# A change to a kernel

A Trainium2 kernel in Tile for eight cores. Each change is traced through the code before it is run; then its result is given, and at the end why.

## The inputs

From the reference program:

~~~python
kernel_name = 'mk_macaron_d2_jaxref_r8_c2bab6'
~~~

The reference program's inputs, by name, type and shape, before any split over the cores:

~~~text
L0_attn_x: bfloat16 [4, 1024, 128]
L0_attn_qkv_w: bfloat16 [384, 128]
L0_attn_qkv_b: bfloat16 [384]
L0_attn_proj_w: bfloat16 [128, 128]
L0_attn_proj_b: bfloat16 [128]
L0_ffn_W_r: bfloat16 [128, 128]
L0_ffn_W_k: bfloat16 [128, 128]
L0_ffn_W_v: bfloat16 [128, 128]
L0_ffn_mu_r: bfloat16 [128]
L0_ffn_mu_k: bfloat16 [128]
L1_attn_Wq: bfloat16 [128, 128]
L1_attn_bq: bfloat16 [128]
L1_attn_Wk: bfloat16 [128, 128]
L1_attn_bk: bfloat16 [128]
L1_attn_Wv: bfloat16 [128, 128]
L1_attn_bv: bfloat16 [128]
L1_attn_Wo: bfloat16 [128, 128]
L1_attn_bo: bfloat16 [128]
L1_ffn_norm_scale: bfloat16 [128]
L1_ffn_w_router: bfloat16 [8, 128]
L1_ffn_w_up: bfloat16 [8, 512, 128]
L1_ffn_w_down: bfloat16 [8, 128, 256]
~~~

## The kernel

This version passes the check below. Parts that the changes do not touch are left out, as marked.

~~~python
import contextlib
import numpy as np
import ml_dtypes
import concourse.bass as bass
import concourse.tile as tile
from concourse import mybir
F32 = mybir.dt.float32
BF = mybir.dt.bfloat16
ALU = mybir.AluOpType
ACTF = mybir.ActivationFunctionType
AX = mybir.AxisListType
NT = 4
H = 16
E = 8
SCALE = 8 ** -0.5
# ... lines 16 to 18 left out
def _consts():
# ... lines 20 to 25 left out
    ident = np.eye(128, dtype=np.float32)
# ... lines 27 to 30 left out
    colm = ((ch // 8) % 4)[:, None] == np.arange(4)[None, :]
# ... lines 32 to 38 left out
    c1 = np.concatenate([ident, rot], 1).astype(bf)
    c2 = np.concatenate([bd, bd16, causal, negm, negm, negm, negm], 1).astype(bf)
    sel = np.zeros((8, 8, 128), np.float32)
    for e in range(8):
        sel[e, e, :] = 1
    c_f = np.concatenate([colm, hm], 1).astype(np.float32)
# ... lines 45 to 50 left out
    return cs.astype(bf), c1, c2, sel.astype(bf), c_f, core
def kernel(tc, ins, outs):
    nc = tc.nc
    out = outs[0]
    V, S, G, T = nc.vector, nc.scalar, nc.gpsimd, nc.tensor
    cs_np, c1_np, c2_np, sel_np, cf_np, core_np = _consts()
    cs_d = nc.inline_tensor(cs_np, name="ropetab")
    c1_d = nc.inline_tensor(c1_np, name="c1tab")
    c2_d = nc.inline_tensor(c2_np, name="c2tab")
    sel_d = nc.inline_tensor(sel_np, name="seltab")
# ... lines 61 to 63 left out
    with st:
        P1 = st.enter_context(tc.sbuf_pool(name="persist", bufs=1))
        W = st.enter_context(tc.sbuf_pool(name="work", bufs=2))
        PP = st.enter_context(tc.sbuf_pool(name="probs", bufs=4))
        SC = st.enter_context(tc.psum_pool(name="sc", bufs=2))
        AC = st.enter_context(tc.psum_pool(name="acc", bufs=1))
# ... lines 70 to 72 left out
        def bank(shape, dt=F32):
            return BG.tile(shape, dt, name="bgt", tag="bgt")
        def sb(shape, dt, name, tag=None):
            return W.tile(shape, dt, name=name, tag=tag or name)
        x_in = ins["L0_attn_x"]
        pid = nc.sync.partition_id()
        half = pid % 2
        x2d = x_in[0, :, :]
        xo = P1.tile([128, NT, 128], BF, name="xo")
        xp = P1.tile([128, NT, 128], BF, name="xp")
        c1 = P1.tile([128, 256], BF, name="c1")
        c2 = P1.tile([128, 144 + 144 + 128 + 512], BF, name="c2")
        sel = P1.tile([8, 8, 128], BF, name="sel")
        cf = P1.tile([128, 20], F32, name="cf")
        ident, rotm = c1[:, 0:128], c1[:, 128:256]
        bdm, bd16, causal, negm = c2[:, 0:144], c2[0:16, 144:288], c2[:, 288:416], c2[:, 416:928]
        colm, hmf = cf[:, 0:4], cf[:, 4:20]
        def wload(name, n, eng):
            t = P1.tile([128, n, 128], BF, name="wl_" + name)
            src = ins[name]
            if len(src.shape) == 3:
                eng.dma_start(out=t[:], in_=src[:, :, :].rearrange("e (n p) c -> p (e n) c", p=128))
# ... lines 95 to 142 stand in the diff
        ecst = P1.tile([128, 8], F32, name="ecst")
        V.memset(ecst[:], float(np.e))
        xoT = P1.tile([128, 513], BF, name="xoT")
        xpT = P1.tile([128, 513], BF, name="xpT")
        kS = [P1.tile([128, 1024], BF, name=f"kS{j}") for j in range(4)]
        V1 = P1.tile([128, 8, 16, 9], BF, name="V1")
        lks = [P1.tile([128, 512], BF, name=f"lks{j}") for j in range(4)]
# ... lines 150 to 163 stand in the diff
        p = bank([128, 3, 128], BF)
        T.transpose(p[:, 1, :], wk_l[:, 0, :], ident)
        T.transpose(p[:, 0, :], wr_l[:, 0, :], ident)
        T.transpose(p[:, 2, :], wv_l[:, 0, :], ident)
        S.activation(fw[:, 2, :], p[:, 1, :], ACTF.Copy, scale=mu_k)
        S.activation(fw[:, 3, :], p[:, 1, :], ACTF.Copy, scale=omu[:, 1:2])
# ... lines 170 to 175 stand in the diff
            mv = sb([128, n, 2], F32, "mv", "mv" + tag)
            for t, a in enumerate(aps):
                V.bn_stats(s6[:, t, :], a)
                V.bn_aggr(mv[:, t, :], s6[:, t, :])
            return mv
        def rstd(mv, n, tag):
            ve = sb([128, n], F32, "ve", "ve" + tag)
            rs = sb([128, n], F32, "rs", "rs" + tag)
# ... lines 184 to 217 stand in the diff
            y = sb([128, n, 128], F32, "y", "y" + tag)
            V.scalar_tensor_tensor(y[:], th[:], 1.0, vp[:], op0=ALU.add, op1=ALU.mult)
            V.scalar_tensor_tensor(x_out, y[:], 0.25, x_res, op0=ALU.mult, op1=ALU.add)
        def vcopy(d, s):
            V.tensor_copy(d, s)
# ... lines 223 to 228 stand in the diff
            T.matmul(p[:, 3, :], qkv_l[:, 1, :], rotm, start=True, stop=True)
            T.matmul(p[:, 0, :], qkv_l[:, 0, :], ident, start=True, stop=True)
            T.matmul(p[:, 1, :], qkv_l[:, 0, :], rotm, start=True, stop=True)
            S.copy(aw[:, 0:4, :], p[:])
# ... lines 233 to 333 stand in the diff
            for c in range(2):
                T.matmul(sps[c][:], qbd[:], kT[:, c * 512:(c + 1) * 512], start=True, stop=True)
# ... lines 336 to 348 stand in the diff
            am = sb([16, 16, 9], F32, "am")
            V.tensor_tensor(am[:], ah[:], bd16.rearrange("p (h d) -> p h d", d=9), op=ALU.mult)
            den = sb([16, 2], F32, "den")
            V.tensor_reduce(den[:, 0:1], am[:, :, 8], axis=AX.X, op=ALU.add)
# ... lines 353 to 362 stand in the diff
            T.matmul(xr[:], ident[:, 127:128], x1p[:, 3, :], start=False, stop=True)
            s6 = sb([1, 6], F32, "hs6")
            mv = sb([1, 2], F32, "hmv")
            V.bn_stats(s6[:], xr[:])
            V.bn_aggr(mv[:], s6[:])
            rs = sb([1, 2], F32, "hrs")
            V.tensor_scalar(rs[:, 0:1], mv[:, 1:2], 1e-5, None, op0=ALU.add)
            G.tensor_tensor(rs[:, 1:2], rs[:, 0:1], nhalf[0:1, 0:1], op=ALU.pow)
            xnr = sb([1, 128], BF, "xnr")
# ... lines 372 to 377 stand in the diff
        upT = P1.tile([128, 8, 4, 128], BF, name="upT")
        dnT = P1.tile([128, 8, 2, 128], BF, name="dnT")
        rtT = P1.tile([128, 8], BF, name="rtT")
# ... lines 381 to 404 stand in the diff
            V.tensor_copy(lw[:], p[:])
        def moe_bufs(i):
            xnT = P1.tile([128, 512], BF, name=f"mxnT{i}")
# ... lines 408 to 414 stand in the diff
            ve = sb([128, 2, n], F32, "mve", "mve" + tag)
            rs = sb([128, 2, n], F32, "mrs", "mrs" + tag)
            V.tensor_scalar(ve[:, 0, :], mv[:, :, 1], 1.0 + 1e-6, 1e-11, op0=ALU.mult, op1=ALU.add)
            G.tensor_tensor(rs[:, 0, :], ve[:, 0, :], nhalf[:, 0:n], op=ALU.pow)
# ... lines 419 to 429 stand in the diff
            sc = sb([128, n, 8], F32, "sc_s", "sc" + tag)
            V.tensor_copy(sc[:], rp[:])
            mx = sb([128, n, 8], F32, "mx", "mx" + tag)
            for t in range(n):
                V.max(mx[:, t, :], sc[:, t, :])
            w = sb([128, 5, n], F32, "wts", "wts" + tag)
            V.tensor_tensor(w[:, 0, :], mx[:, :, 1], mx[:, :, 0], op=ALU.subtract)
            G.tensor_tensor(w[:, 1, :], ecst[:, 0:n], w[:, 0, :], op=ALU.pow)
            V.tensor_scalar(w[:, 2, :], w[:, 1, :], 2.0, 2.0, op0=ALU.mult, op1=ALU.add)
            V.reciprocal(w[:, 3, :], w[:, 2, :])
            V.tensor_tensor(w[:, 4, :], w[:, 3, :], w[:, 1, :], op=ALU.mult)
            dw = sb([128, n], F32, "dw", "dw" + tag)
            V.tensor_tensor(dw[:], w[:, 3, :], w[:, 4, :], op=ALU.subtract)
            cb = sb([128, n, 8], F32, "cb", "cb" + tag)
            comb = sb([128, n, 8], BF, "comb", "comb" + tag)
            for t in range(n):
# ... lines 446 to 457 stand in the diff
                    cbc = sb([128, N], BF, "cbc", "cbc" + tag)
                    S.copy(cbc[:], bc[:])
                    V.tensor_tensor(xs[:, e, c0:c0 + N], xnT[:, c0:c0 + N], cbc[:], op=ALU.mult)
                else:
                    V.tensor_tensor(xs[:, e, c0:c0 + N], xnT[:, c0:c0 + N], bc[:], op=ALU.mult)
            ab = sb([128, 2, n], F32, "ab", "ab" + tag)
            V.tensor_scalar(ab[:, 0, :], rs[:, 1, :], 0.5, 1.0, op0=ALU.mult, op1=ALU.add)
# ... lines 465 to 470 stand in the diff
            c0, N = t0 * 128, n * 128
            nb = 2 if n <= 2 else 1
            acc = AC.tile([128, n, 128], F32, name="macc", tag="acc")
            first = True
            for e in range(E):
                for b0 in range(0, 2, nb):
                    k = unit_no[0]
                    unit_no[0] += 1
                    if k % 3 < 2:
                        ps = SC.tile([128, 2, 512], F32, name="ps", tag="ps")
                        gp, upp = ps[:, 0, 0:nb * N], ps[:, 1, 0:nb * N]
                    else:
                        g_, u_ = bank([128, nb * N]), bank([128, nb * N])
                        gp, upp = g_[:], u_[:]
                    for b in range(nb):
                        T.matmul(gp[:, b * N:(b + 1) * N], upT[:, e, 2 + b0 + b, :], xnT[:, c0:c0 + N], start=True, stop=True)
                    for b in range(nb):
                        T.matmul(upp[:, b * N:(b + 1) * N], upT[:, e, b0 + b, :], xs[:, e, c0:c0 + N], start=True, stop=True)
                    sg = W.tile([128, nb * N], BF, name="sg", tag="sg" + tag)
                    S.activation(sg[:], gp, ACTF.Silu)
                    hh = W.tile([128, nb, N], BF, name="hh", tag="hh" + tag)
                    V.tensor_tensor(hh[:].rearrange("p b n -> p (b n)"), sg[:], upp, op=ALU.mult)
                    for b in range(nb):
                        for t in range(n):
# ... lines 495 to 536 stand in the diff
        lnT([x4[:, 3, :]], [(0, 1, lT[:, 384:512])], "l1", vcopy)
        lq = P1.tile([128, 512], BF, name="lq")
        lk = P1.tile([128, 512], BF, name="lk")
        lkt = P1.tile([128, 4, 128], BF, name="lkt")
        G.memset(lv[:, :, :, 8], 1.0)
        for j in range(4):
            G.memset(lks[j][:], 0.0)
# ... lines 544 to 555 stand in the diff
            T.matmul(p[:], lw[:, i, :], lT[:], start=True, stop=True)
            sp_last = S.activation(dst[:], p[:], ACTF.Softplus, bias=b)
        st_s = P1.tile([128, 4, 144], BF, name="st_s")
        for c in (4, 1, 2, 3):
            p = bank([128, 144])
            for t in range(c):
                T.matmul(p[:], lkt[:, t, :], lv[:, t, :, :], start=(t == 0), stop=(t == c - 1))
            V.tensor_tensor(st_s[:, c - 1, :], p[:], bdm, op=ALU.mult)
        stall = P1.tile([128, 8, 144], BF, name="stall")
        with tc.collective(replica_groups=[list(range(8))], shared_outs=[stall[:]], sems=1) as cc:
            (recv,) = cc.sems
            inc = cc.remote_dma_broadcast_einops(stall[:], st_s[:, 3, :], remote_sem=recv, repeat="R p f -> S p R f")
            cc.wait_inc(recv, inc, acquire=[stall[:]])
        lqm = P1.tile([128, NT, 4, 128], BF, name="lqm")
        for j in range(4):
            V.tensor_copy(lks[j][32 * j:32 * j + 32, :], lk[32 * j:32 * j + 32, :])
        for m in range(4):
            V.tensor_scalar(lqm[:, :, m, :], lq[:].rearrange("p (t q) -> p t q", q=128), colm[:, m:m + 1], None, op0=ALU.mult)
# ... lines 574 to 582 stand in the diff
                on_act = pr == 1
                for s in range(2):
                    T.matmul(ps[:, s, :], lks[2 * pr + s][:, t * 128:(t + 1) * 128], lqm[:, t, :, :], start=True, stop=not on_act)
                    if on_act:
                        T.matmul(ps[:, s, :], ident, negm, start=False, stop=True)
                dst = ams[t][:, 2 * pr:2 * pr + 2, :, :]
                if on_act:
                    S.activation(dst.rearrange("p s m q -> p (s m q)"), ps[:].rearrange("p s q -> p (s q)"), ACTF.Relu)
                else:
                    V.tensor_tensor(dst.rearrange("p s m q -> p (s m) q"), ps[:].rearrange("p s (m q) -> p (s m) q", q=128), causal.unsqueeze(1).to_broadcast([128, 8, 128]), op=ALU.mult)
        def lin_pair(t0):
            acc = AC.tile([128, 2, 16, 9], F32, name="acc", tag="acc")
            first = True
            for i in range(2):
                t = t0 + i
                if t > 0:
                    T.matmul(acc[:, i, :, :].rearrange("p h d -> p (h d)"), lq[:, t * 128:(t + 1) * 128], st_s[:, t - 1, :], start=first, stop=False, skip_group_check=True)
                    first = False
                for h in range(H):
                    T.matmul(acc[:, i, h, :], ams[t][:, h // 4, h % 4, :], lv[:, t, h, :], start=first, stop=False, skip_group_check=True)
                    first = False
            for i in range(2):
                t = t0 + i
                T.matmul(acc[:, i, :, :].rearrange("p h d -> p (h d)"), lq[:, t * 128:(t + 1) * 128], sprev[:], start=False, stop=True, skip_group_check=True)
            heads_out(acc, 2, lw[:, 3, :], rows[:, 2, :], x4[:, t0:t0 + 2, :], x5[:, t0:t0 + 2, :], "2")
        lin_scores(0)
        lin_scores(1)
        V.tensor_tensor(stw[:], stall[:], core[:, 8:16].unsqueeze(2).to_broadcast([128, 8, 144]), op=ALU.mult)
        V.tensor_reduce(sprev[:], stw[:].rearrange("p r f -> p f r"), axis=AX.X, op=ALU.add)
# ... lines 612 to 614 left out
        moe_prep(mb2, x5, 0, 2, "q2", True)
        lin_pair(2)
        with tc.issue_after(sp_last.ins):
            S.activation(dmo[:, 2:3], lq[:, 0:1], ACTF.Silu)
        evs = []
        for g in range(2):
            t0 = 2 * g
            if g == 1:
                moe_prep(mb2, x5, t0, 2, "q2", True)
            moe_main(mb2, x6b[:, t0:t0 + 2, :], t0, 2, "q2")
            every = P1.tile([128, 8, 256], BF, name=f"every{g}")
            with tc.collective(replica_groups=[list(range(8))], shared_outs=[every[:]], sems=1) as cc:
                (recv,) = cc.sems
                inc = cc.remote_dma_broadcast_einops(every[:], x6b[:, t0:t0 + 2, :].rearrange("p t c -> p (t c)"), remote_sem=recv, repeat="R p f -> S p R f")
                cc.wait_inc(recv, inc, acquire=[every[:]])
            evs.append(every)
            o2 = out[:, :, :].flatten_outer_dims().rearrange("(r t p) c -> p r t c", p=128, t=NT)
            for r in range(8):
                (nc.sync if r % 2 else nc.scalar).dma_start(out=o2[:, r, t0:t0 + 2, :], in_=every[:, r, :].rearrange("p (t c) -> p t c", c=128))
~~~

## The check

Each version is built for the chip and then run in the instruction-level simulator with its race detector on. The run must end, and the outputs must be finite and agree with the reference within bounds. A version can fail by a data race, a semaphore race, a deadlock, NaN or inf, wrong values, a read of memory that it has not written, or a refusal by the build. The simulator fills memory that was never written with NaN and refuses most reads of bytes that still belong to an earlier tile. Tile gives a tile its slot at its first write; tiles of one tag take their slots in the order in which the code first writes them, while other ready work may be reordered; a deadlock over slots is found when the kernel is built.

## Change 1, to the kernel above

~~~diff
--- before.py
+++ after.py
@@ -95,48 +95,51 @@
             else:
                 eng.dma_start(out=t[:], in_=src[:, :].rearrange("(n p) c -> p n c", p=128))
             return t
+        def row(t, name, eng, sl=None):
+            src = ins[name]
+            eng.dma_start(out=t, in_=(src[:] if sl is None else src[sl]).rearrange("(a c) -> a c", a=1))
         nc.sync.dma_start(out=xo[:], in_=x2d[bass.ds(half * 512, 512), :].rearrange("(t p) c -> p t c", p=128))
         nc.sync.dma_start(out=xp[:], in_=x2d[bass.ds((1 - half) * 512, 512), :].rearrange("(t p) c -> p t c", p=128))
         nc.scalar.dma_start(out=c1[:], in_=c1_d[:, :])
-        vecA = P1.tile([5, 128], BF, name="vecA")
+        vecA = P1.tile([2, 128], BF, name="vecA")
         vecB = P1.tile([3, 128], BF, name="vecB")
-        def vrow(t, name, r, eng, n=1):
-            src = ins[name]
-            eng.dma_start(out=t[r:r + n, :], in_=src[:].rearrange("(n c) -> n c", n=n))
-        vrow(vecA, "L0_ffn_mu_r", 0, nc.scalar)
-        vrow(vecA, "L0_ffn_mu_k", 1, nc.scalar)
-        vrow(vecA, "L0_attn_qkv_b", 2, nc.gpsimd, 3)
+        row(vecA[0:1, :], "L0_ffn_mu_r", nc.scalar)
+        row(vecA[1:2, :], "L0_ffn_mu_k", nc.scalar)
         wk_l = wload("L0_ffn_W_k", 1, nc.scalar)
         wr_l = wload("L0_ffn_W_r", 1, nc.scalar)
         wv_l = wload("L0_ffn_W_v", 1, nc.scalar)
         core = P1.tile([128, 16], F32, name="core")
         nc.sync.dma_start(out=core[:], in_=core_d[bass.ds(pid, 1), :, :].rearrange("a p c -> (a p) c"))
         qkv_l = wload("L0_attn_qkv_w", 3, nc.scalar)
+        qb = P1.tile([1, 3, 128], BF, name="qb")
+        row(qb[:].rearrange("p a c -> p (a c)"), "L0_attn_qkv_b", nc.sync)
         cso = P1.tile([128, 2, 512], BF, name="cso")
         csp = P1.tile([128, 2, 512], BF, name="csp")
         nc.sync.dma_start(out=cso[:], in_=cs_d[bass.ds(half, 1), :, :, :].rearrange("a p k t -> (a p) k t"))
         nc.sync.dma_start(out=cf[:], in_=cf_d[:, :])
+        nc.sync.dma_start(out=csp[:], in_=cs_d[bass.ds(1 - half, 1), :, :, :].rearrange("a p k t -> (a p) k t"))
         pw_l = wload("L0_attn_proj_w", 1, nc.sync)
-        nc.sync.dma_start(out=csp[:], in_=cs_d[bass.ds(1 - half, 1), :, :, :].rearrange("a p k t -> (a p) k t"))
         rows = P1.tile([1, 4, 128], BF, name="rows")
         for i, nm in enumerate(("L0_attn_proj_b", "L1_attn_bv", "L1_attn_bo", "L1_attn_bk")):
-            nc.sync.dma_start(out=rows[:, i, :], in_=ins[nm][:].rearrange("(a c) -> a c", a=1))
-        vrow(vecB, "L1_attn_bq", 0, nc.sync)
-        vrow(vecB, "L1_attn_bk", 1, nc.sync)
-        vrow(vecB, "L1_ffn_norm_scale", 2, nc.sync)
+            row(rows[:, i, :], nm, nc.sync)
+        for i, nm in enumerate(("L1_attn_bq", "L1_attn_bk", "L1_ffn_norm_scale")):
+            row(vecB[i:i + 1, :], nm, nc.sync)
         nc.sync.dma_start(out=c2[:], in_=c2_d[:, :])
-        nc.sync.dma_start(out=sel[:], in_=sel_d[:, :, :])
         rt_l = P1.tile([8, 128], BF, name="rt_l")
         nc.sync.dma_start(out=rt_l[:], in_=ins["L1_ffn_w_router"][:, :])
+        up_l = wload("L1_ffn_w_up", 32, nc.sync)
         dn_l = P1.tile([128, 8, 256], BF, name="dn_l")
         nc.sync.dma_start(out=dn_l[:], in_=ins["L1_ffn_w_down"][:, :, :].rearrange("e p h -> p e h"))
-        up_l = wload("L1_ffn_w_up", 32, nc.sync)
+        nc.sync.dma_start(out=sel[:], in_=sel_d[:, :, :])
         l1_l = {n: wload("L1_attn_" + n, 1, nc.sync) for n in ("Wq", "Wk", "Wv", "Wo")}
-        dmy = P1.tile([128, 8], BF, name="dmy")
+        dmy = P1.tile([128, 128], BF, name="dmy")
         dmo = P1.tile([128, 8], BF, name="dmo")
         V.memset(dmy[:], 0.0)
         S.activation(dmo[:, 0:1], dmy[:, 0:1], ACTF.Exp)
-        ones = P1.tile([16, 128], BF, name="ones")
+        p = bank([128, 128])
+        for i in range(36):
+            T.matmul(p[:], dmy[:], dmy[:], start=True, stop=True)
+        ones = P1.tile([16, 256], BF, name="ones")
         V.memset(ones[:], 1.0)
         nhalf = P1.tile([128, 16], F32, name="nhalf")
         V.memset(nhalf[:], -0.5)
@@ -150,14 +153,12 @@
         lv = P1.tile([128, 4, 16, 9], BF, name="lv")
         G.memset(V1[:, :, :, 8], 1.0)
         for j in range(4):
-            V.memset(kS[j][:], 0.0)
-        vT = P1.tile([128, 8], F32, name="vT")
-        vTb = P1.tile([128, 8], BF, name="vTb")
-        p = bank([128, 5], BF)
-        T.transpose(p[:], vecA[:], ident[0:5, 0:5])
-        V.tensor_copy(vT[:, 0:5], p[:])
-        S.copy(vTb[:, 0:5], p[:])
-        mu_r, mu_k, bq0, bk0, bq0r, bk0r = (vT[:, i:i + 1] for i in (0, 1, 2, 3, 5, 6))
+            (V if j < 3 else G).memset(kS[j][:], 0.0)
+        vT = P1.tile([128, 2], F32, name="vT")
+        p = bank([128, 2], BF)
+        T.transpose(p[:], vecA[:], ident[0:2, 0:2])
+        V.tensor_copy(vT[:], p[:])
+        mu_r, mu_k = (vT[:, i:i + 1] for i in (0, 1))
         omu = P1.tile([128, 2], F32, name="omu")
         V.tensor_scalar(omu[:], vT[:, 0:2], -1.0, 1.0, op0=ALU.mult, op1=ALU.add)
         fw = P1.tile([128, 5, 128], BF, name="fw")
@@ -170,6 +171,9 @@
         S.activation(fw[:, 0, :], p[:, 0, :], ACTF.Copy, scale=mu_r)
         S.activation(fw[:, 1, :], p[:, 0, :], ACTF.Copy, scale=omu[:, 0:1])
         S.copy(fw[:, 4, :], p[:, 2, :])
+        def run(g):
+            for _ in g:
+                pass
         def ln_stats(aps, tag):
             n = len(aps)
             s6 = sb([128, n, 6], F32, "s6", "s6" + tag)
@@ -184,34 +188,45 @@
             V.tensor_scalar(ve[:], mv[:, :, 1], 1e-5, None, op0=ALU.add)
             G.tensor_tensor(rs[:], ve[:], nhalf[:, 0:n], op=ALU.pow)
             return rs
-        def lnT(aps, dsts, tag, evac):
+        def lnT_g(aps, dsts, tag, evac):
             n = len(aps)
             mv = ln_stats(aps, tag)
             rs = rstd(mv, n, tag)
             xn = sb([128, n, 128], BF, "xn", "xn" + tag)
+            for t in range(n):
+                V.tensor_scalar(xn[:, t, :], aps[t], mv[:, t, 0:1], rs[:, t:t + 1], op0=ALU.subtract, op1=ALU.mult)
+            yield 1 + n
             p = bank([128, n, 128], BF)
             for t in range(n):
-                V.tensor_scalar(xn[:, t, :], aps[t], mv[:, t, 0:1], rs[:, t:t + 1], op0=ALU.subtract, op1=ALU.mult)
                 T.transpose(p[:, t, :], xn[:, t, :], ident)
             for t0, m, d in dsts:
                 evac(d, p[:, t0:t0 + m, :].rearrange("p n c -> p (n c)"))
-        def ffn(xT, c0, n, x_res, x_out, tag):
+            yield 1
+        def lnT(*a):
+            run(lnT_g(*a))
+        def ffn_g(xT, c0, n, x_res, x_out, tag, act):
             N = n * 128
             cur = xT[:, 1 + c0:1 + c0 + N]
             prv = xT[:, c0:c0 + N]
             kp = bank([128, N])
             T.matmul(kp[:], fw[:, 2, :], cur, start=True, stop=False)
             T.matmul(kp[:], fw[:, 3, :], prv, start=False, stop=True)
+            ka = sb([128, N], BF, "ka", "ka" + tag)
+            kr = sb([128, N], BF, "kr", "kr" + tag)
+            if act:
+                S.activation(kr[:], kp[:], ACTF.Relu)
+            else:
+                V.tensor_scalar(kr[:], kp[:], 0.0, None, op0=ALU.max)
+            V.tensor_tensor(ka[:], kr[:], kr[:], op=ALU.mult)
+            if n > 1:
+                yield 1
             rp = bank([128, n, 128])
             for t in range(n):
                 T.matmul(rp[:, t, :], cur[:, t * 128:(t + 1) * 128], fw[:, 0, :], start=True, stop=False)
                 T.matmul(rp[:, t, :], prv[:, t * 128:(t + 1) * 128], fw[:, 1, :], start=False, stop=True)
-            ka = sb([128, N], BF, "ka", "ka" + tag)
-            kr = sb([128, N], BF, "kr", "kr" + tag)
-            V.tensor_scalar(kr[:], kp[:], 0.0, None, op0=ALU.max)
-            V.tensor_tensor(ka[:], kr[:], kr[:], op=ALU.mult)
             th = sb([128, n, 128], BF, "th", "th" + tag)
             S.activation(th[:], rp[:], ACTF.Tanh, scale=0.5)
+            yield 1
             vp = bank([128, n, 128])
             for t in range(n):
                 T.matmul(vp[:, t, :], ka[:, t * 128:(t + 1) * 128], fw[:, 4, :], start=True, stop=True)
@@ -223,6 +238,7 @@
         def scopy(d, s):
             S.copy(d, s)
         aw = P1.tile([128, 6, 128], BF, name="aw")
+        brow = P1.tile([1, 4, 128], BF, name="brow")
         def qkv_weights():
             p = bank([128, 4, 128])
             T.matmul(p[:, 2, :], qkv_l[:, 1, :], ident, start=True, stop=True)
@@ -233,101 +249,100 @@
             p = bank([128, 128], BF)
             T.transpose(p[:], qkv_l[:, 2, :], ident)
             S.copy(aw[:, 4, :], p[:])
-            p = bank([128, 2])
-            T.matmul(p[:], rotm, vTb[:, 2:4], start=True, stop=True)
-            V.tensor_copy(vT[:, 5:7], p[:])
+            src = qb[:, 0:2, :]
+            dst = brow[:].rearrange("p (w r) c -> p w r c", r=2)
+            G.tensor_copy(dst[:, :, 0, :], src)
+            s2 = src.rearrange("p w (i two) -> p w i two", two=2)
+            d2 = dst[:, :, 1, :].rearrange("p w (i two) -> p w i two", two=2)
+            G.tensor_scalar(d2[:, :, :, 0], s2[:, :, :, 1], -1.0, None, op0=ALU.mult)
+            G.tensor_copy(d2[:, :, :, 1], s2[:, :, :, 0])
         pbias = P1.tile([1, 128], BF, name="pbias")
-        def proj_weights():
-            p = bank([128, 128], BF)
-            T.transpose(p[:], pw_l[:, 0, :], ident)
-            V.tensor_copy(aw[:, 5, :], p[:])
-            p = bank([1, 128])
-            T.matmul(p[:], vTb[:, 4:5], aw[:, 5, :], start=True, stop=False)
-            T.matmul(p[:], ones[0:1, 0:1], rows[:, 0, :], start=False, stop=True)
-            V.tensor_copy(pbias[:], p[:])
         x1 = P1.tile([128, NT, 128], F32, name="x1")
         x1p = P1.tile([128, NT, 128], BF, name="x1p")
         aoT = P1.tile([128, 512], BF, name="aoT")
         apT = P1.tile([128, 512], BF, name="apT")
         kT = P1.tile([128, 1024], BF, name="kT")
-        qT = P1.tile([128, 512], BF, name="qT")
         Qm = P1.tile([128, NT, 4, 128], BF, name="Qm")
-        def rope(dst, wi, xT, tab, b, br, N, tag=""):
-            a = bank([128, N])
-            T.matmul(a[:], aw[:, wi, :], xT, start=True, stop=True)
-            r = bank([128, N])
-            T.matmul(r[:], aw[:, wi + 1, :], xT, start=True, stop=True)
-            t1 = sb([128, N], BF, "t1", f"t1{tag}_{N}")
-            t2 = sb([128, N], BF, "t2", f"t2{tag}_{N}")
-            V.scalar_tensor_tensor(t1[:], a[:], b, tab[:, 0, :], op0=ALU.add, op1=ALU.mult)
-            V.scalar_tensor_tensor(t2[:], r[:], br, tab[:, 1, :], op0=ALU.add, op1=ALU.mult)
-            V.tensor_tensor(dst, t1[:], t2[:], op=ALU.add)
-        def unit_pre(own, t0, evac):
+        def proj_rope(ws, xT, tab, N, tag):
+            k = len(ws)
+            a = bank([128, k, 2, N])
+            for i, w in enumerate(ws):
+                for r in range(2):
+                    T.matmul(a[:, i, r, :], aw[:, w + r, :], xT, start=True, stop=False)
+                    T.matmul(a[:, i, r, :], brow[:, w + r, :], ones[0:1, 0:N], start=False, stop=True)
+            t = sb([128, k, 2, N], BF, "rt", "rt" + tag)
+            V.tensor_tensor(t[:], a[:], tab.unsqueeze(1).to_broadcast([128, k, 2, N]), op=ALU.mult)
+            return t
+        def qmask(t0, n, q):
+            for m in range(4):
+                V.tensor_scalar(Qm[:, t0:t0 + n, m, :], q, colm[:, m:m + 1], None, op0=ALU.mult)
+        def pre_g(own, t0, n, tag, evac, act):
             xT, xr, x1_, aT, tab = (xoT, xo, x1, aoT, cso) if own else (xpT, xp, x1p, apT, csp)
-            tag = "u"
-            n = 2
             c0, N = t0 * 128, n * 128
             kb = t0 + (0 if own else 4)
-            ffn(xT, c0, n, xr[:, t0:t0 + n, :], x1_[:, t0:t0 + n, :], tag)
-            lnT([x1_[:, t0 + i, :] for i in range(n)], [(0, n, aT[:, c0:c0 + N])], tag, evac)
-            rope(kT[:, kb * 128:kb * 128 + N], 2, aT[:, c0:c0 + N], tab[:, :, c0:c0 + N], bk0, bk0r, N)
+            kc = slice(kb * 128, kb * 128 + N)
+            yield from ffn_g(xT, c0, n, xr[:, t0:t0 + n, :], x1_[:, t0:t0 + n, :], tag, act)
+            yield from lnT_g([x1_[:, t0 + i, :] for i in range(n)], [(0, n, aT[:, c0:c0 + N])], tag, evac)
+            xa = aT[:, c0:c0 + N]
+            tb = tab[:, :, c0:c0 + N]
+            if own and n == 1:
+                t = proj_rope([2, 0], xa, tb, N, tag)
+                q = sb([128, N], BF, "q", "q" + tag)
+                V.tensor_tensor(kT[:, kc], t[:, 0, 0, :], t[:, 0, 1, :], op=ALU.add)
+                V.tensor_tensor(q[:], t[:, 1, 0, :], t[:, 1, 1, :], op=ALU.add)
+            else:
+                t = proj_rope([2], xa, tb, N, tag)
+                V.tensor_tensor(kT[:, kc], t[:, 0, 0, :], t[:, 0, 1, :], op=ALU.add)
             for j in range(4):
-                eng = V if own else G
-                eng.tensor_copy(kS[j][32 * j:32 * j + 32, kb * 128:kb * 128 + N], kT[32 * j:32 * j + 32, kb * 128:kb * 128 + N])
-            if own:
-                rope(qT[:, c0:c0 + N], 0, aT[:, c0:c0 + N], tab[:, :, c0:c0 + N], bq0, bq0r, N)
-                for m in range(4):
-                    V.tensor_scalar(Qm[:, t0:t0 + n, m, :], qT[:, c0:c0 + N].rearrange("p (t q) -> p t q", q=128), colm[:, m:m + 1], None, op0=ALU.mult)
+                sl = slice(32 * j, 32 * j + 32)
+                if act:
+                    (S.copy if j < 2 else G.tensor_copy)(kS[j][sl, kc], kT[sl, kc])
+                else:
+                    (V if own else G).tensor_copy(kS[j][sl, kc], kT[sl, kc])
+            if own and n == 1:
+                qmask(t0, n, q[:].unsqueeze(1))
+            yield 1
             vp = bank([128, n, 128])
             for t in range(n):
                 T.matmul(vp[:, t, :], aT[:, c0 + t * 128:c0 + (t + 1) * 128], aw[:, 4, :], start=True, stop=True)
             evac(V1[:, kb:kb + n, :, 0:8], vp[:].rearrange("p t (h d) -> p t h d", d=8))
+            yield 1
+            if own and n > 1:
+                t = proj_rope([0], xa, tb, N, tag)
+                q = sb([128, N], BF, "q", "q" + tag)
+                V.tensor_tensor(q[:], t[:, 0, 0, :], t[:, 0, 1, :], op=ALU.add)
+                qmask(t0, n, q[:].rearrange("p (t q) -> p t q", q=128))
+                yield 1
         x2 = P1.tile([128, NT, 128], F32, name="x2")
         x3 = P1.tile([128, NT, 128], F32, name="x3")
         x4 = P1.tile([128, NT, 128], F32, name="x4")
         x2T = P1.tile([128, 513], BF, name="x2T")
-        last_exp = [None]
-        def att_start(qts):
-            acc = AC.tile([128, len(qts), 16, 9], F32, name="acc", tag="acc")
-            return [acc, True]
-        def att_units(stt, qts, kbs):
-            acc = stt[0]
-            for kb in kbs:
-                for qi, qt in enumerate(qts):
-                    for pr in range(2):
-                        ps = SC.tile([128, 2, 512], F32, name="ps", tag="ps")
-                        for s in range(2):
-                            T.matmul(ps[:, s, :], kS[2 * pr + s][:, kb * 128:(kb + 1) * 128], Qm[:, qt, :, :], start=True, stop=True)
-                        pt = PP.tile([128, 2, 4, 128], BF, name="pt")
-                        i = S.activation(pt[:].rearrange("p s m q -> p (s m q)"), ps[:].rearrange("p s q -> p (s q)"), ACTF.Exp, scale=SCALE)
-                        last_exp[0] = i
-                        for s in range(2):
-                            for m in range(4):
-                                h = (2 * pr + s) * 4 + m
-                                T.matmul(acc[:, qi, h, :], pt[:, s, m, :], V1[:, kb, h, :], start=stt[1], stop=(kb == 7), skip_group_check=True)
-                                stt[1] = False
-        def heads_out(acc, n, wo, bias_row, x_res, x_out, tag):
+        def heads_out_g(acc, n, wo, bias_row, x_res, x_out, tag):
             rec = sb([128, n, 16], F32, "rec", "rec" + tag)
             V.reciprocal(rec[:], acc[:, :, :, 8])
             at = sb([128, n, 16, 8], BF, "at", "at" + tag)
             V.tensor_tensor(at[:], acc[:, :, :, 0:8], rec[:].unsqueeze(3).to_broadcast([128, n, 16, 8]), op=ALU.mult)
+            yield 1
             p = bank([128, n, 128], BF)
             for t in range(n):
                 T.transpose(p[:, t, :], at[:, t, :, :].rearrange("p h d -> p (h d)"), ident)
             atT = sb([128, n, 128], BF, "atT", "atT" + tag)
             V.tensor_copy(atT[:], p[:])
+            yield 1
             yp = bank([128, n, 128])
             for t in range(n):
                 T.matmul(yp[:, t, :], atT[:, t, :], wo, start=True, stop=False)
-                T.matmul(yp[:, t, :], ones[0:1, :], bias_row, start=False, stop=True)
+                T.matmul(yp[:, t, :], ones[0:1, 0:128], bias_row, start=False, stop=True)
             V.tensor_tensor(x_out, yp[:], x_res, op=ALU.add)
-        def halo_query(dst):
-            qh = sb([128, 1], BF, "qh")
-            rope(qh[:], 0, apT[:, 511:512], csp[:, :, 511:512], bq0, bq0r, 1)
+        def heads_out(*a):
+            run(heads_out_g(*a))
+        def halo_g(dst):
+            t = proj_rope([0], apT[:, 511:512], csp[:, :, 511:512], 1, "h")
             qhf = sb([128, 1], F32, "qhf")
-            V.tensor_copy(qhf[:], qh[:])
+            V.tensor_tensor(qhf[:], t[:, 0, 0, :], t[:, 0, 1, :], op=ALU.add)
             qbd = sb([128, 16], BF, "qbd")
             V.tensor_scalar(qbd[:], hmf, qhf[:], None, op0=ALU.mult)
+            yield 2
             ph = sb([16, 1024], BF, "ph")
             hm = sb([16, 4], F32, "hmx")
             sps = [bank([16, 512]) for _ in range(2)]
@@ -336,13 +351,16 @@
                 V.reduce_max(hm[:, c:c + 1], sps[c][:], axis=AX.X)
             V.tensor_tensor(hm[:, 2:3], hm[:, 0:1], hm[:, 1:2], op=ALU.max)
             V.tensor_scalar(hm[:, 3:4], hm[:, 2:3], -SCALE, None, op0=ALU.mult)
+            yield 2
             for c in range(2):
                 S.activation(ph[:, c * 512:(c + 1) * 512], sps[c][:], ACTF.Exp, scale=SCALE, bias=hm[:, 3:4])
+            yield 2
             pp = bank([128, 8, 16], BF)
             for kb in range(8):
                 T.transpose(pp[:, kb, :], ph[:, kb * 128:(kb + 1) * 128], ident[0:16, 0:16])
             pht = sb([128, 8, 16], BF, "pht")
             V.tensor_copy(pht[:], pp[:])
+            yield 1
             ah = bank([16, 16, 9])
             for kb in range(8):
                 T.matmul(ah[:], pht[:, kb, :], V1[:, kb, :, :], start=(kb == 0), stop=(kb == 7))
@@ -353,10 +371,12 @@
             V.reciprocal(den[:, 1:2], den[:, 0:1])
             amn = sb([16, 16, 8], BF, "amn")
             V.tensor_scalar(amn[:], am[:, :, 0:8], den[:, 1:2], None, op0=ALU.mult)
+            yield 2
             ap_ = bank([128, 1])
             T.matmul(ap_[:], amn[:].rearrange("p h d -> p (h d)"), ones[:, 0:1], start=True, stop=True)
             ahT = sb([128, 1], BF, "ahT")
             V.tensor_copy(ahT[:], ap_[:])
+            yield 1
             xr = bank([1, 128])
             T.matmul(xr[:], ahT[:], aw[:, 5, :], start=True, stop=False)
             T.matmul(xr[:], ones[0:1, 0:1], pbias[:], start=False, stop=False)
@@ -372,6 +392,7 @@
             V.tensor_scalar(xnr[:], xr[:], mv[:, 0:1], rs[:, 1:2], op0=ALU.subtract, op1=ALU.mult)
             hfb = sb([1, 1], BF, "hfb")
             V.tensor_copy(hfb[:], core[0:1, 0:1])
+            yield 3
             hp = bank([128, 1])
             T.matmul(hp[:], xnr[:], hfb[:], start=True, stop=True)
             V.tensor_copy(dst, hp[:])
@@ -381,24 +402,38 @@
         vT2 = P1.tile([128, 3], F32, name="vT2")
         bq1, bk1, nscale = (vT2[:, i:i + 1] for i in range(3))
         lw = P1.tile([128, 4, 128], BF, name="lw")
-        def late_weights():
-            p = bank([128, 3], BF)
-            T.transpose(p[:], vecB[:], ident[0:3, 0:3])
-            V.tensor_copy(vT2[:], p[:])
-            p = bank([128, 8], BF)
-            T.transpose(p[:], rt_l[:], ident[0:8, 0:8])
-            V.tensor_scalar(rtT[:], p[:], nscale, None, op0=ALU.mult)
+        def weights_g():
+            p = bank([128, 130], BF)
+            T.transpose(p[:, 0:128], pw_l[:, 0, :], ident)
+            T.transpose(p[:, 128:129], qb[:, 2, :], ident[0:1, 0:1])
+            V.tensor_copy(aw[:, 5, :], p[:, 0:128])
+            bvc = sb([128, 1], BF, "bvc")
+            V.tensor_copy(bvc[:], p[:, 128:129])
+            yield 1
+            p = bank([1, 128])
+            T.matmul(p[:], bvc[:], aw[:, 5, :], start=True, stop=False)
+            T.matmul(p[:], ones[0:1, 0:1], rows[:, 0, :], start=False, stop=True)
+            V.tensor_copy(pbias[:], p[:])
+            yield 1
+            p = bank([128, 12], BF)
+            T.transpose(p[:, 0:8], rt_l[:], ident[0:8, 0:8])
+            T.transpose(p[:, 8:11], vecB[:], ident[0:3, 0:3])
+            V.tensor_copy(vT2[:], p[:, 8:11])
+            V.tensor_scalar(rtT[:], p[:, 0:8], nscale, None, op0=ALU.mult)
+            yield 1
+            for e in range(8):
+                p = bank([128, 4, 128], BF)
+                for i in range(4):
+                    T.transpose(p[:, i, :], up_l[:, e * 4 + i, :], ident)
+                V.tensor_scalar(upT[:, e, :, :], p[:], nscale, None, op0=ALU.mult)
+                yield 1
             for e2 in range(4):
-                p = bank([128, 8, 128], BF)
-                for i in range(8):
-                    T.transpose(p[:, i, :], up_l[:, e2 * 8 + i, :], ident)
-                V.tensor_scalar(upT[:, 2 * e2:2 * e2 + 2, :, :], p[:].rearrange("p (e b) c -> p e b c", b=4), nscale, None, op0=ALU.mult)
-            for e4 in range(2):
-                p = bank([128, 8, 128], BF)
-                for i in range(8):
-                    e, b = e4 * 4 + i // 2, i % 2
+                p = bank([128, 4, 128], BF)
+                for i in range(4):
+                    e, b = e2 * 2 + i // 2, i % 2
                     T.transpose(p[:, i, :], dn_l[:, e, b * 128:(b + 1) * 128], ident)
-                V.tensor_copy(dnT[:, e4 * 4:e4 * 4 + 4, :, :], p[:].rearrange("p (e b) c -> p e b c", b=2))
+                V.tensor_copy(dnT[:, e2 * 2:e2 * 2 + 2, :, :], p[:].rearrange("p (e b) c -> p e b c", b=2))
+                yield 1
             p = bank([128, 4, 128], BF)
             for i, n in enumerate(("Wq", "Wk", "Wv", "Wo")):
                 T.transpose(p[:, i, :], l1_l[n][:, 0, :], ident)
@@ -408,7 +443,7 @@
             xs = P1.tile([128, 8, 512], BF, name=f"mxs{i}")
             xsk = P1.tile([128, NT, 128], F32, name=f"mxsk{i}")
             return xnT, xs, xsk
-        def moe_prep(mb, x_in, t0, n, tag, split):
+        def moe_prep_g(mb, x_in, t0, n, tag, split):
             xnT, xs, xsk = mb
             c0, N = t0 * 128, n * 128
             mv = ln_stats([x_in[:, t0 + i, :] for i in range(n)], tag)
@@ -419,11 +454,14 @@
             V.tensor_scalar(ve[:, 1, :], mv[:, :, 1], 1e-5, None, op0=ALU.add)
             G.tensor_tensor(rs[:, 1, :], ve[:, 1, :], nhalf[:, 0:n], op=ALU.pow)
             xn = sb([128, n, 128], BF, "mxn", "mxn" + tag)
+            for t in range(n):
+                V.tensor_scalar(xn[:, t, :], x_in[:, t0 + t, :], mv[:, t, 0:1], rs[:, 0, t:t + 1], op0=ALU.subtract, op1=ALU.mult)
+            yield 4
             p = bank([128, n, 128], BF)
             for t in range(n):
-                V.tensor_scalar(xn[:, t, :], x_in[:, t0 + t, :], mv[:, t, 0:1], rs[:, 0, t:t + 1], op0=ALU.subtract, op1=ALU.mult)
                 T.transpose(p[:, t, :], xn[:, t, :], ident)
             V.tensor_copy(xnT[:, c0:c0 + N], p[:].rearrange("p n c -> p (n c)"))
+            yield 1
             rp = bank([128, n, 8])
             for t in range(n):
                 T.matmul(rp[:, t, :], xnT[:, c0 + t * 128:c0 + (t + 1) * 128], rtT[:], start=True, stop=True)
@@ -446,12 +484,15 @@
                 V.tensor_scalar(cb[:, t, :], sc[:, t, :], mx[:, t, 0:1], dw[:, t:t + 1], op0=ALU.is_equal, op1=ALU.mult)
                 V.tensor_scalar(cb[:, t, :], cb[:, t, :], w[:, 4, t:t + 1], None, op0=ALU.add)
                 V.scalar_tensor_tensor(comb[:, t, :], sc[:, t, :], mx[:, t, 1:2], cb[:, t, :], op0=ALU.is_ge, op1=ALU.mult)
+            yield 4
             p = bank([8, n, 128], BF)
             for t in range(n):
                 T.transpose(p[:, t, :], comb[:, t, :], ident)
             cT = sb([8, N], BF, "cT", "cT" + tag)
             V.tensor_copy(cT[:], p[:].rearrange("p n c -> p (n c)"))
             for e in range(E):
+                if e % 2 == 0:
+                    yield 1
                 bc = bank([128, N])
                 T.matmul(bc[:], sel[:, e, :], cT[:], start=True, stop=True)
                 if split:
@@ -465,6 +506,8 @@
             V.scalar_tensor_tensor(ab[:, 1, :], rs[:, 1, :], -0.5, mv[:, :, 0], op0=ALU.mult, op1=ALU.mult)
             for t in range(n):
                 V.tensor_scalar(xsk[:, t0 + t, :], x_in[:, t0 + t, :], ab[:, 0, t:t + 1], ab[:, 1, t:t + 1], op0=ALU.mult, op1=ALU.add)
+        def moe_prep(*a):
+            run(moe_prep_g(*a))
         unit_no = [0]
         def moe_main(mb, x_out, t0, n, tag):
             xnT, xs, xsk = mb
@@ -495,42 +538,102 @@
                             T.matmul(acc[:, t, :], hh[:, b, t * 128:(t + 1) * 128], dnT[:, e, b0 + b, :], start=first, stop=(e == E - 1), skip_group_check=True)
                             first = False
             V.tensor_tensor(x_out, acc[:], xsk[:, t0:t0 + n, :], op=ALU.add)
-        lnT([xo[:, 0, :], xo[:, 1, :], xp[:, 3, :]], [(0, 2, xoT[:, 1:257]), (2, 1, xpT[:, 385:513])], "i", scopy)
+        lnT([xo[:, 0, :], xp[:, 3, :]], [(0, 1, xoT[:, 1:129]), (1, 1, xpT[:, 385:513])], "i2", scopy)
         V.tensor_scalar(xoT[:, 0:1], xpT[:, 512:513], core[:, 0:1], None, op0=ALU.mult)
         qkv_weights()
-        unit_pre(True, 0, scopy)
-        lnT([xo[:, 2, :], xo[:, 3, :]], [(0, 2, xoT[:, 257:513])], "i", scopy)
+        run(pre_g(True, 0, 1, "u1", scopy, True))
+        lnT([xo[:, 1, :]], [(0, 1, xoT[:, 129:257])], "i1", scopy)
+        run(pre_g(True, 1, 1, "u1", scopy, True))
+        lnT([xo[:, 2, :], xo[:, 3, :]], [(0, 2, xoT[:, 257:513])], "i2", scopy)
         V.tensor_scalar(xpT[:, 0:1], xoT[:, 512:513], core[:, 1:2], None, op0=ALU.mult)
-        unit_pre(True, 2, vcopy)
-        s01 = att_start([0, 1])
-        att_units(s01, [0, 1], [0, 1, 2, 3])
-        lnT([xp[:, 0, :], xp[:, 1, :], xp[:, 2, :]], [(0, 3, xpT[:, 1:385])], "i", vcopy)
-        unit_pre(False, 0, vcopy)
-        unit_pre(False, 2, vcopy)
-        proj_weights()
-        att_units(s01, [0, 1], [4, 5, 6, 7])
-        heads_out(s01[0], 2, aw[:, 5, :], pbias[:], x1[:, 0:2, :], x2[:, 0:2, :], "2")
-        s2 = att_start([2])
-        att_units(s2, [2], range(8))
-        heads_out(s2[0], 1, aw[:, 5, :], pbias[:], x1[:, 2:3, :], x2[:, 2:3, :], "1")
-        s3 = att_start([3])
-        att_units(s3, [3], range(8))
-        heads_out(s3[0], 1, aw[:, 5, :], pbias[:], x1[:, 3:4, :], x2[:, 3:4, :], "1")
-        late_weights()
-        halo_query(x2T[:, 0:1])
+        gB = pre_g(True, 2, 2, "u2", vcopy, False)
         mb1 = moe_bufs(1)
-        def mid(t0, n):
+        def mid_g(t0, n):
             tag = f"m{n}"
-            lnT([x2[:, t0 + i, :] for i in range(n)], [(0, n, x2T[:, 1 + t0 * 128:1 + (t0 + n) * 128])], tag, vcopy)
-            ffn(x2T, t0 * 128, n, x2[:, t0:t0 + n, :], x3[:, t0:t0 + n, :], tag)
-            moe_prep(mb1, x3, t0, n, tag, False)
-        mid(0, 2)
-        mid(2, 1)
-        with tc.issue_after(last_exp[0].ins):
+            yield from lnT_g([x2[:, t0 + i, :] for i in range(n)], [(0, n, x2T[:, 1 + t0 * 128:1 + (t0 + n) * 128])], tag, vcopy)
+            yield from ffn_g(x2T, t0 * 128, n, x2[:, t0:t0 + n, :], x3[:, t0:t0 + n, :], tag, False)
+            yield from moe_prep_g(mb1, x3, t0, n, tag, False)
+        def other_g():
+            yield from lnT_g([xp[:, 0, :], xp[:, 1, :], xp[:, 2, :]], [(0, 3, xpT[:, 1:385])], "o3", vcopy)
+            yield from pre_g(False, 0, 2, "u2", vcopy, False)
+            yield from pre_g(False, 2, 2, "u2", vcopy, False)
+        def wh_g():
+            yield from weights_g()
+            yield 1
+            yield from halo_g(x2T[:, 0:1])
+        class Group:
+            def __init__(self, qts):
+                self.qts, self.acc, self.left = qts, None, 16 * len(qts)
+        g01, g2, g3 = Group([0, 1]), Group([2]), Group([3])
+        units = [(g01, 0, 0, 0), (g01, 0, 0, 1)]
+        units += [(g01, qi, kb, pr) for kb, qi in ((1, 0), (0, 1), (1, 1)) for pr in range(2)]
+        units += [(g01, qi, kb, pr) for kb in range(2, 8) for qi in range(2) for pr in range(2)]
+        units += [(g, 0, kb, pr) for g in (g2, g3) for kb in range(8) for pr in range(2)]
+        streams = []
+        last_exp = None
+        def finish_group_g(g):
+            t0, n = g.qts[0], len(g.qts)
+            yield from heads_out_g(g.acc, n, aw[:, 5, :], pbias[:], x1[:, t0:t0 + n, :], x2[:, t0:t0 + n, :], f"{n}")
+            if t0 < 3:
+                yield 1
+                yield from mid_g(t0, n)
+        def u_scores(u):
+            g, qi, kb, pr = u
+            ps = SC.tile([128, 2, 512], F32, name="ps", tag="ps")
+            for s in range(2):
+                T.matmul(ps[:, s, :], kS[2 * pr + s][:, kb * 128:(kb + 1) * 128], Qm[:, g.qts[qi], :, :], start=True, stop=True)
+            return ps
+        def u_exp(u, ps):
+            pt = PP.tile([128, 2, 4, 128], BF, name="pt")
+            i = S.activation(pt[:].rearrange("p s m q -> p (s m q)"), ps[:].rearrange("p s q -> p (s q)"), ACTF.Exp, scale=SCALE)
+            return pt, i
+        def u_pv(u, pt):
+            g, qi, kb, pr = u
+            first = g.acc is None
+            if first:
+                g.acc = AC.tile([128, len(g.qts), 16, 9], F32, name="acc", tag="acc")
+            for s in range(2):
+                for m in range(4):
+                    h = (2 * pr + s) * 4 + m
+                    T.matmul(g.acc[:, qi, h, :], pt[:, s, m, :], V1[:, kb, h, :], start=first, stop=(kb == 7), skip_group_check=True)
+                    first = False
+            g.left -= 1
+        def step(i, limit):
+            done = 0
+            for st_ in list(streams):
+                if done >= limit:
+                    return
+                if st_[0] <= i:
+                    try:
+                        w = next(st_[1])
+                        st_[0] = i + (w or 1)
+                    except StopIteration:
+                        streams.remove(st_)
+                    done += 1
+        region = tc.manual_schedule(engines={mybir.EngineType.PE, mybir.EngineType.Activation})
+        with region:
+            streams += [[0, gB], [3, other_g()], [12, wh_g()]]
+            ps = u_scores(units[0])
+            prev = None
+            for i, u in enumerate(units):
+                nps = u_scores(units[i + 1]) if i + 1 < len(units) else None
+                pt, last_exp = u_exp(u, ps)
+                step(i, 1 if i < 30 else 2)
+                if prev is not None:
+                    u_pv(*prev)
+                    if prev[0][0].left == 0:
+                        streams.insert(0, [i, finish_group_g(prev[0][0])])
+                prev = (u, pt)
+                ps = nps
+            u_pv(*prev)
+        for st_ in streams:
+            run(st_[1])
+        run(finish_group_g(g3))
+        with tc.issue_after(last_exp.ins):
             S.activation(dmo[:, 1:2], dmy[:, 1:2], ACTF.Silu)
             moe_main(mb1, x4[:, 0:3, :], 0, 3, "3")
-        mid(3, 1)
-        with tc.issue_after(last_exp[0].ins):
+        run(mid_g(3, 1))
+        with tc.issue_after(last_exp.ins):
             moe_main(mb1, x4[:, 3:4, :], 3, 1, "1")
         lT = P1.tile([128, 512], BF, name="lT")
         lnT([x4[:, i, :] for i in range(3)], [(0, 3, lT[:, 0:384])], "l3", vcopy)
@@ -544,12 +647,12 @@
         p = bank([128, 4, 128])
         for t in range(4):
             T.matmul(p[:, t, :], lT[:, t * 128:(t + 1) * 128], lw[:, 1, :], start=True, stop=False)
-            T.matmul(p[:, t, :], ones[0:1, :], rows[:, 3, :], start=False, stop=True)
+            T.matmul(p[:, t, :], ones[0:1, 0:128], rows[:, 3, :], start=False, stop=True)
         S.activation(lkt[:], p[:], ACTF.Softplus)
         p = bank([128, 4, 128])
         for t in range(4):
             T.matmul(p[:, t, :], lT[:, t * 128:(t + 1) * 128], lw[:, 2, :], start=True, stop=False)
-            T.matmul(p[:, t, :], ones[0:1, :], rows[:, 1, :], start=False, stop=True)
+            T.matmul(p[:, t, :], ones[0:1, 0:128], rows[:, 1, :], start=False, stop=True)
         V.tensor_copy(lv[:, :, :, 0:8], p[:].rearrange("p t (h d) -> p t h d", d=8))
         for i, (dst, b) in ((1, (lk, bk1)), (0, (lq, bq1))):
             p = bank([128, 512])
@@ -574,9 +677,9 @@
         stw = P1.tile([128, 8, 144], F32, name="stw")
         sprev = P1.tile([128, 144], BF, name="sprev")
         x5 = P1.tile([128, NT, 128], F32, name="x5")
-        mb2 = moe_bufs(2)
+        mb2 = mb1
         x6b = P1.tile([128, NT, 128], BF, name="x6b")
-        ams = [P1.tile([128, 4, 4, 128], BF, name=f"lam{t}") for t in range(NT)]
+        ams = [W.tile([128, 4, 4, 128], BF, name="lam", tag="lam") for t in range(NT)]
         def lin_scores(t):
             for pr in range(2):
                 ps = SC.tile([128, 2, 512], F32, name="ps", tag="ps")
~~~

### Trace

1. The diff, in order.
 - Loads: `vrow` becomes `row`; `vecA` shrinks to [2,128]; `qb` [1,3,128] is added; DMAs are reordered.
 - `dmy` grows to [128,128]; 36 warm-up matmuls; `ones` is [16,256].
 - `vT` [128,2]; one `kS` memset moves to `G`.
 - `lnT`, `ffn`, `heads_out`, `halo`, weights and `moe_prep` become generators with `yield`.
 - `brow` [1,4,128] carries q/k bias rows; `proj_rope` replaces `rope`; `qmask` writes `Qm`.
 - `pre_g` replaces `unit_pre`, writing `kT`, `kS`, `V1`.
 - Main part: `units`, `streams`, `step`, and a `manual_schedule` region on PE and Activation.
 - `mb2 = mb1`; `ams` moves to `W`, tag `lam`, two slots.

2. Bias rows. `brow` viewed "(w r)" puts plain rows at 0 and 2 and rotated rows at 1 and 3. `aw` is laid out q, q-rot, k, k-rot, so `w + r` matches. The K=1 matmul `brow[:, w + r, :]` against `ones[0:1, 0:N]` adds the bias on partitions, with N at most 256, which `ones` covers. `G` touches SBUF only. Closed.

3. PSUM sizes. `bank([128, k, 2, N])` has k=2, N=128 or k=1, N=256: 512 fp32, exactly 2 KiB, the bank limit the Trainium skill states on its PSUM page. The accumulation groups follow one another inside the bank, each start then stop, in disjoint columns, so a later clear of the bits spoils no open group. `bank([128, 130], BF)` is 260 B. Closed.

4. `ones[0:1, 0:128]` replaces `ones[0:1, :]` in the three printed bias uses that needed 128 columns, and `ident[0:1, 0:1]` fits the one-row transpose of `qb[:, 2, :]`. Closed.

5. Does the hand-made interleave emit each write before its reader? Dependencies come from traced order, so a reader traced first is not made to wait for a later writer; the later write waits for the reader. `units` has 8 entries for kb 0 and 1, then four per kb: kb2 is 8–11, kb3 12–15, kb4 16–19, kb6 24–27; g2 is 32–47, g3 48–63. Iteration i traces `u_scores(units[i + 1])`, exp i, `step(i, ...)`, then PV of unit i-1. So scores of unit u follow step u-2, and its PV follows step u+1.

6. Chunks of `gB`: kp (wait 1), rp (1), vp with stats (`yield 1 + n` = 3), transposes (1), K (1), V1 (1), Q (1), end. With limit 1: step 0 kp, 1 rp, 2 vp, 5 transposes, 6 K, 7 V1, 8 Q, 9 StopIteration, which also costs the step through `done += 1`. Unit 8 needs K of kb2 by step 6: met exactly. Its PV follows step 9 and V1 came at 7. This part closes.

7. `other_g` starts at 3. Step 3 runs its stats chunk, with n=3 and wait 4, so it is due at 7. Steps 7, 8 and 9 go to `gB`, first in the list. Step 10 transposes; 11 kp; 12 rp; 13 vp and stats, wait 3, due at 16. Steps 14 and 15 go to `wh_g`. Step 16 transposes; 17 writes K of kb 4 and 5; 18 writes `V1[:, 4:6, :, 0:8]`.

8. Readers of kb4: scores of unit 16 are traced in iteration 15, before step 15, while K comes at step 17. `kS` was set to zero by memset, so that read is finite but carries zero keys.

9. PV of unit 16 is traced in iteration 17 after step 17: `T.matmul(g.acc[:, qi, h, :], pt[:, s, m, :], V1[:, kb, h, :], ...)` with kb=4. Who wrote those bytes? `G.memset(V1[:, :, :, 8], 1.0)` writes column 8 only; columns 0 to 7 of kb 4 are written solely by `evac(V1[:, kb:kb + n, :, 0:8], ...)`, at step 18. The matmul therefore reads eight never-written columns per head. Could the scheduler move the evacuation earlier? PE is held in traced order in the region, and the write is traced after the read, so it must follow it. The suspicion holds.

10. Further on: step 18 V1, 19 kp, 20 rp, 21 vp (due 24), 22 and 23 `wh_g`, 24 transposes, 25 K of kb 6 and 7, 26 V1. Unit 24 scores are traced in iteration 23 and its PV after step 25: the same slip, with V1 one step late again.

11. The halo. By step 29 `wh_g` has run six chunks (14, 15, 22, 23, 28, 29). It then gets one per step and reaches chunk 16 at 39, so halo begins at 40 and needs seven more chunks with extra waits. `finish_group_g(g01)` enters at iteration 32: steps 33, 34, 35 heads, 36 stats (wait 3), 39 transposes, 40 the ffn kp chunk. That reads `prv = xT[:, c0:c0 + N]`, `x2T[:, 0:256]`, whose column 0 only the halo writes, later. A second never-written read.

12. `finish_group_g(g01)` uses `aw[:, 5, :]` and `pbias`, chunks 1 and 2 of `wh_g` at steps 14 and 15, before step 33. Closed. `sps` is the only bank tile alive across yields; the `BG` size is left out. The `lam` order for tiles 2 and 3 is in lines left out, so nothing is concluded. `mb2 = mb1` only adds tracked dependencies.

13. Weighing. The `V1` read of kb 4 is certain on every schedule and comes first in the traced PE order; the unfilled `x2T` column follows, and the zero keys alone would give wrong values. The simulator's fill would then spread NaN through `acc`, but the cause met first is the read of unwritten `V1` bytes. The forecast is failure by an unwritten read, with NaN as its sign.

Verdict before the run: it reads memory that it has not written, or goes out of bounds (chance of passing: 5 in 100).

### Result

The version read memory that it had not written, or went out of bounds.

~~~text
concourse.bass_interp.WorkerFailure: Worker process crashed during simulation: 1 (exit code 1), 2 (exit code 1), 3 (exit code 1), 4 (exit code 1), 5 (exit code 1), 6 (exit code 1), 7 (exit code 1), 8 (exit code 1)
Worker 1 raised RuntimeError: Attempt to read data for sbuf tensor V1_223 (id: 42) accessed memory that's partially uninitialized
(The other workers' errors are in this exception's `raised`, and on stderr.)
~~~

## Trying a fix

Step 9 found it: `V1_223` (id 42) is `V1`, partly unwritten at kb 4 by the count, which Worker 1's error matches. Steps 8 and 10 share its root, the limit of one chunk below iteration 30. Step 11's `x2T` read also needs `wh_g` started by 10.

~~~diff
--- before.py
+++ after.py
@@ -613,5 +613,5 @@
         region = tc.manual_schedule(engines={mybir.EngineType.PE, mybir.EngineType.Activation})
         with region:
-            streams += [[0, gB], [3, other_g()], [12, wh_g()]]
+            streams += [[0, gB], [3, other_g()], [10, wh_g()]]
             ps = u_scores(units[0])
             prev = None
@@ -619,5 +619,5 @@
                 nps = u_scores(units[i + 1]) if i + 1 < len(units) else None
                 pt, last_exp = u_exp(u, ps)
-                step(i, 1 if i < 30 else 2)
+                step(i, 2)
                 if prev is not None:
                     u_pv(*prev)
~~~

With two chunks a step, `other_g` writes keys at steps 14 and 22 and `V1` at 15 and 23, all before their readers. `wh_g` started at 10 fills `x2T` column 0 at step 39, ahead of the kp chunk at 40. Both score deadlines and the halo's are met with no step to spare. Between the halo's `sps` chunks at 28 and 30 no other stream takes a bank. Values hidden by the first failure remain the main risk. Chance of passing: 85 in 100.

The patched version passed the check.

The pass confirms the two lines together; it does not show that the start at 10 was needed, since no run tested that line alone, and the patched version was not run on a chip. The patch cures the fault by tracing writers first. It gives up the one-chunk pacing before iteration 30. The order still rests on a fixed step count, so a `yield` added to `gB`, `other_g`, `weights_g` or `halo_g` can break it.

## Why change 1 failed

The deciding rule is Tile's: dependencies follow traced order, so a write traced after a read cannot supply that read; the write waits for the read instead. In the original kernel `unit_pre(False, 0, vcopy)` and `unit_pre(False, 2, vcopy)` were traced before `att_units(s01, [0, 1], [4, 5, 6, 7])`, and `halo_query(x2T[:, 0:1])` before `mid(0, 2)`. A chip would be harmed: the matmul would add leftover SBUF bytes into `acc` (not run).

The trace in hindsight. The forecast of an unwritten read was right, but step 13's "with NaN as its sign" was not borne out: the simulator stopped at the read itself and reported no NaN. Step 9 decided it; steps 6, 7 and 10 recount correctly. Step 3 is incomplete: "has k=2, N=128 or k=1, N=256" leaves out `halo_g`, where k=1 and N=1 give 2 fp32; its conclusion stands. The failing run settles the `V1` doubt only. The one error printed is Worker 1's; it names `V1_223` but no block index, so kb 4 comes from the count. The zero keys of step 8 and the `x2T` column of step 11 never showed in a run of their own; by count the patched version removes both. Step 9's "PE is held in traced order in the region" is a guess about the builder, not needed. Step 12 left `BG` and the `lam` order open on unprinted lines.

To carry over. When producers become generators advanced by a step budget between consumers, count the step at which each buffer's write is traced against the iteration that traces its first read, including the steps lost to earlier streams and to `StopIteration`.
